# A change to a kernel

A Trainium2 kernel in raw Bass. Each change is traced through the code before it is run; then its result is given, and at the end why.

## The inputs

From the reference program:

~~~python
kernel_name = 'mk_adaln_d1_jaxref_r4_26d60f'
~~~

The reference program's inputs, by name, type and shape:

~~~text
L0_attn_X: float32 [2, 1024, 512]
L0_attn_W_in: float32 [512, 1536]
L0_attn_b_in: float32 [1536]
L0_attn_W_out: float32 [512, 512]
L0_attn_b_out: float32 [512]
L0_attn_gamma: float32 [512]
L0_attn_beta: float32 [512]
L0_ffn_gate_w: float32 [512, 8]
L0_ffn_w_gate: float32 [8, 512, 352]
L0_ffn_w_up: float32 [8, 512, 352]
L0_ffn_w_down: float32 [8, 352, 512]
L0_ffn_sw_gate: float32 [512, 704]
L0_ffn_sw_up: float32 [512, 704]
L0_ffn_sw_down: float32 [704, 512]
L0_c: float32 [2, 512]
L0_wmod: float32 [512, 3072]
~~~

## The kernel

This version passes the check below. Parts that the changes do not touch are left out, as marked.

~~~python
import numpy as np
import concourse.bass as bass
from concourse import mybir
from contextlib import ExitStack
F32, F32R, I32 = mybir.dt.float32, mybir.dt.float32r, mybir.dt.int32
ALU, ACT, AX = mybir.AluOpType, mybir.ActivationFunctionType, mybir.AxisListType
P = 128
B, S, D = 2, 1024, 512
T = B * S
NT = T // P
GT = 4
GN = GT * P
NG = T // GN
DC = D // P
ROT = D // 2
EPS = 1e-5
E, H, HS = 8, 352, 704
SM = [min(P, HS - P * m) for m in range(-(-HS // P))]
RM = [min(P, H - P * m) for m in range(-(-H // P))]
NS, NR = len(SM), len(RM)
# ... lines 21 to 23 left out
COLS = ROUNDS * E * CT
# ... lines 25 to 27 left out
MOD = ["sa", "ca", "ga", "sb", "cb", "gb"]
WEIGHTS = ["sa", "ca", "K", "V", "ga", "sb", "cb", "gb", "Q", "O"]
PIECES = [(w, h) for w in WEIGHTS for h in range(2)]
PIECES += [(w, k) for k in range(DC) for w in ("sgate", "sup")]
PIECES += [("sdown", k) for k in range(NS // 2)]
# ... lines 33 to 35 left out
def build(nc, X, W_in, b_in, W_out, b_out, gamma, beta, gate_w, w_gate, w_up, w_down,
# ... lines 37 to 45 left out
    with ctx:
        ctx.enter_context(nc.allow_non_contiguous_dma(reason="vectors of a few hundred values"))
        def sem(name):
            return ctx.enter_context(nc.semaphore(name))
        def region(stack):
            return lambda name, shape, dt=F32: stack.enter_context(nc.sbuf_tensor(name, shape, dt))
        sb = region(ctx)
# ... lines 53 to 61 left out
        xt = sb("xt", [P, NG, 2, DC, GN], F32R)
        with ExitStack() as a1_phase:
# ... lines 64 to 67 left out
            sq = al("sq", [P, 2, GN])
        with ExitStack() as r_phase:
            ew1 = region(r_phase)("ew1", [P, 2, EW], F32R)
        sgu = sb("sgu", [P, 2, DC, 2 * HS], F32R)
        UP_LAST, UP_COL = HS, HS + SM[-1]
        bc_s = sb("bc_s", [P, B, D])
        bc_c = sb("bc_c", [P, B, D])
        bc_ga = sb("bc_ga", [P, B, D])
        bc_gb = sb("bc_gb", [P, B, D])
        bout, mabs = bc_gb[:, 0, :], bc_gb[0:B, 1, :]
        ident = sb("ident", [P, P])
        ones = sb("ones", [P, P])
        upper = sb("upper", [P, P])
        nhalf = sb("nhalf", [P, 2 * GT])
        cT = sb("cT", [P, DC, B])
        scT = sb("scT", [P, DC, B])
        gb_col = sb("gb_col", [P, 2, DC])
        b_col = sb("b_col", [P, 3, DC])
        a_part = sb("a_part", [P, NG, DC])
        a_col = sb("a_col", [P, B, 2, DC])
        st6 = sb("st6", [P, GT, 6])
        mv = sb("mv", [P, GT, 2])
        ve = sb("ve", [P, GT])
        rs = sb("rs", [P, GT])
# ... lines 92 to 98 stand in the diff
        gi = sb("gi", [P, 2, CT], I32)
        si = sb("si", [P, 2, CT], I32)
        wc = sb("wc", [P, 2, 2, CT])
        begin = sb("begin", [P, 5])
        with ExitStack() as a_phase:
            al = region(a_phase)
            with ExitStack() as a1_phase:
                al1 = region(a1_phase)
                rows1 = al1("rows1", [P, GT, D])
                rk = al1("rk", [P, 2, GN])
                rv = al1("rv", [P, 2, GN])
            wq = al("wq", [P, 2, DC, D], F32R)
            with ExitStack() as a1_phase:
                al1 = region(a1_phase)
                xn = al1("xn", [P, GT, D])
                hb = al1("hb", [P, 2, D])
                v12 = al1("v12", [P, 2, GN])
            wo = al("wo", [P, 2, DC, D], F32R)
# ... lines 117 to 123 left out
            tmp = al("tmp", [P, DC, GN])
# ... lines 125 to 127 left out
        with ExitStack() as s_phase:
# ... lines 129 to 135 left out
            sd = al("sd", [P, 2, NS, D], F32R)
            gtS = al("gtS", [P, 2, NS, GN], F32R)
            xrow = al("xrow", [P, 2, D])
            srow = al("srow", [P, 2, D])
            with ExitStack() as routing:
                al2 = region(routing)
                iota8 = al2("iota8", [P, NT, E])
                sc = al2("sc", [P, NT, E])
                eq = al2("eq", [P, NT, E])
                oh = al2("oh", [P, 2, NT, E])
                both = al2("both", [P, NT, E])
                within = al2("within", [P, NT, E])
                upto = al2("upto", [P, 3, NT, E])
                mx = al2("mx", [P, 2, NT, 1])
                wt = al2("wt", [P, 2, NT, 1])
                ix = al2("ix", [P, 2, NT, 1])
                rr = al2("rr", [P, 2, NT, 1])
                rd = al2("rd", [P, 2, NT, 1])
                qq = al2("qq", [P, 2, NT, 1])
                sl = al2("sl", [P, 2, NT, 1])
                sidx = al2("sidx", [P, 2 * NT], I32)
                rec = al2("rec", [P, 2, NT, 2], I32)
            ewst = al("ewst", [P, 2, NR * D])
            tab = al("tab", [P, TCOLS, 2], I32)
            w01 = al("w01", [P, 2, TCOLS])
            gidx = al("gidx", [P, TCOLS], I32)
        gbuf = [a[:, 0, :] for a in (bc_s, bc_c, bc_ga)]
        a1_rows = (rows, rows1)
        ygate = bc_gb
# ... lines 165 to 171 stand in the diff
            return bank[Q_BANKS[(DC * (g + 2) + 1 + k) % 3] if k < 2 else Y_BANKS[k]]
        def s_down_bank(t):
            return bank[(6, 7, 0)[t % 3] if t < NT - GT else (6, 7)[t % 2]]
        consts = sem("consts")
        small_in, bias_in, table_in = sem("small_in"), sem("bias_in"), sem("table_in")
        c_in = sem("c_in")
        sc_ready = sem("sc_ready")
        early_in = [sem(f"early_in{i}") for i in range(EARLY)]
        piece_in = [sem(f"piece_in{i}") for i in range(2)]
        mod_mm, mod_row, mod_out = sem("mod_mm"), sem("mod_row"), sem("mod_out")
        first_mm, first_read = sem("first_mm"), sem("first_read")
        bc_in = [sem(f"bc_in{i}") for i in range(len(MODS))]
        bout_in = sem("bout_in")
        hi_done, lo_done = sem("hi_done"), sem("lo_done")
        x_in = [sem(f"x_in{j}") for j in range(2 * GT)]
        dve_step, pool_step = sem("dve_step"), sem("pool_step")
        ve_ready, rs_ready = sem("ve_ready"), sem("rs_ready")
        h_ready, h_read, base_ready = sem("h_ready"), sem("h_read"), sem("base_ready")
        base_out = [sem(f"base_out{j}") for j in range(2 * GT)]
        xn_ready, t_mm, t_hi, t_lo = sem("xn_ready"), sem("t_mm"), sem("t_hi"), sem("t_lo")
        kv_mm, kv_copied, sq_ready, sq_mm = sem("kv_mm"), sem("kv_copied"), sem("sq_ready"), sem("sq_mm")
        v_turned, prod, nrm_ready, w_ready = sem("v_turned"), sem("prod"), sem("nrm_ready"), sem("w_ready")
        w_mm, a_done, a_ready = sem("w_mm"), sem("a_done"), sem("a_ready")
        q_mm, qa_hi, qa_lo, y_mm = sem("q_mm"), sem("qa_hi"), sem("qa_lo"), sem("y_mm")
        base_in = [sem(f"base_in{j}") for j in range(GT)]
        x2_ready, h2_half, h2_ready = sem("x2_ready"), sem("h2_half"), sem("h2_ready")
# ... lines 198 to 203 stand in the diff
        both_ready, rank_mm, rank_read = sem("both_ready"), sem("rank_mm"), sem("rank_read")
        slots_ready, loops_ready, cols_ready = sem("slots_ready"), sem("loops_ready"), sem("cols_ready")
        s_gu_mm, s_silu, s_mul, s_hi, s_lo = sem("s_gu_mm"), sem("s_silu"), sem("s_mul"), sem("s_hi"), sem("s_lo")
        s_down_mm, s_row = sem("s_down_mm"), sem("s_row")
        x2_in = [sem(f"x2_in{i}") for i in range(2)]
        s_out = [sem(f"s_out{i}") for i in range(2)]
        ew_in = [sem(f"ew_in{q}") for q in range(3)]
        ew_hi, ew_lo = sem("ew_hi"), sem("ew_lo")
        gi_ready, si_ready, picked_in = sem("gi_ready"), sem("si_ready"), sem("picked_in")
        wc_ready, gs_ready, gsel_ready = sem("wc_ready"), sem("gs_ready"), sem("gsel_ready")
        rt_mm, rt_hi, rt_lo = sem("rt_mm"), sem("rt_hi"), sem("rt_lo")
        gu_mm, r_silu, r_mul, r_hi, r_lo = sem("gu_mm"), sem("r_silu"), sem("r_mul"), sem("r_hi"), sem("r_lo")
        down_mm, y_ready, y_out, added = sem("down_mm"), sem("y_ready"), sem("y_out"), sem("added")
        ew, ht = (ew0, ew1), (ht0, ht1)
        EW_AT = {0: 0, 1: 1, 3: 2}
        ROWS_AT = [(), (0, 1), (), (2, 3), (), (4,)]
        GB_AT = [(), (), (0,), (), (1, 2), (3,), (4,)]
# ... lines 221 to 255 left out
        def _(sp):
# ... lines 257 to 290 left out
            def load_x(t):
# ... lines 292 to 294 left out
                sp.dma_start(a1_rows[g % 2][:, t % GT, :], tile_rows(X, t)).then_inc(x_in[slot], 16)
# ... lines 296 to 303 left out
            def spread_mod(i):
# ... lines 305 to 307 left out
                dst = {"ga": bc_ga, "sb": bc_s, "cb": bc_c, "gb": bc_gb}[w]
                if w in ("sb", "cb"):
# ... lines 310 to 314 left out
            for b in range(B):
                sp.dma_start(cT[:, :, b], c[b, :].rearrange("(k p) -> p k", p=P)).then_inc(c_in, 16)
            for n in range(4):
                load_piece(n)
            for t in range(GT):
                load_x(t)
            for n in range(4, EARLY):
                load_piece(n)
            sp.dma_start(gb_col[:, 0, :], gamma.rearrange("(k p) -> p k", p=P)).then_inc(small_in, 16)
            sp.dma_start(gb_col[:, 1, :], beta.rearrange("(k p) -> p k", p=P)).then_inc(small_in, 16)
            load_piece(8)
            load_piece(9)
            sp.dma_start(bout, b_out.partition_broadcast(P)).then_inc(bout_in, 16)
            for i, part in enumerate((1, 2, 0)):
                seg = b_in[part * D:(part + 1) * D]
                sp.dma_start(b_col[:, i, 0:2], seg[0:ROT].rearrange("(p k) -> p k", k=2)).then_inc(bias_in, 16)
                sp.dma_start(b_col[:, i, 2:4], seg[ROT:D].rearrange("(k p) -> p k", p=P)).then_inc(bias_in, 16)
            for t in range(GT, 2 * GT):
# ... lines 333 to 339 stand in the diff
            load_piece(11)
            for t in range(GT):
                store_base(t)
                load_x(2 * GT + t)
            store_mod(3)
            load_piece(12)
            load_piece(13)
            for t in range(GT, 2 * GT):
                store_base(t)
                load_x(2 * GT + t)
            store_mod(4)
            load_piece(14)
            load_piece(15)
            for t in range(2 * GT, NT):
                store_base(t)
            store_mod(5)
            load_piece(16)
            load_piece(17)
# ... lines 358 to 373 left out
            for g in range(NG):
# ... lines 375 to 386 left out
                if g == 0:
                    sp.dma_start(out[T:T + CAP, :], X[0:CAP, :]).then_inc(pad_in, 16)
# ... lines 389 to 402 left out
            def load_expert(w, par, pieces=range(3)):
                e = w % E if isinstance(w, int) else sp.snap(w % E)
# ... lines 405 to 424 left out
            sp.wait_ge(lg_mm, NG)
# ... lines 426 to 430 left out
                    sp.dma_start(tab[:, 0:COLS, :], slot_d.rearrange("(p c) two -> p c two", p=P)).then_inc(tab_in, 16)
                    sp.wait_ge(lo_done, len(SPLITS))
                    load_expert(0, 0, (0, 1))
                if t == 3 * GT:
                    load_expert(0, 0, (2,))
                store_s(t)
            sp.wait_ge(loops_ready, 1)
            n = nc.sync.value_load(loops[0:1, 0:1], min_val=E // 2, max_val=ROUNDS * E // 2)
            with sp.Fori(0, n) as i:
                for par in range(2):
                    load_expert(2 * i + par + 1, 1 - par)
        @block.gpsimd
        def _(pool):
            steps = [0]
            def link(ins):
                steps[0] += 1
                ins.then_inc(pool_step, 1)
# ... lines 448 to 453 stand in the diff
            pool.affine_select(out=ident[:, :], in_=ident[:, :], compare_op=ALU.not_equal, fill=1.0,
                               base=0, pattern=[[-1, P]], channel_multiplier=1).then_inc(consts, 1)
            pool.wait_ge(consts, 3)
            pool.affine_select(out=upper[:, :], in_=ones[:, :], compare_op=ALU.is_gt, fill=0.0,
                               base=0, pattern=[[1, P]], channel_multiplier=-1).then_inc(consts, 1)
            def norm_power(n):
                pool.wait_ge(ve_ready, n + 1)
                pool.tensor_tensor(rs[:, :], ve[:, :], nhalf[:, 0:GT], ALU.pow).then_inc(rs_ready, 1)
            def hb_slot(g, j):
                return (rv if g == 0 and j >= 2 else hb)[:, j % 2, :]
            def add_bias(g, j):
                pool.wait_ge(h_ready, GT * g + j + 1)
                if g:
                    pool.wait_ge(base_ready, GT * g + j - 1)
                pool.tensor_tensor(hb_slot(g, j), hx[:, j, :], bout, ALU.add).then_inc(h_read, 1)
            def finish_base(g, j):
                row = a1_rows[g % 2][:, j, :]
                pool.wait_ge(h_read, GT * g + j + 1)
                link(pool.tensor_tensor(hb_slot(g, j), hb_slot(g, j), bc_ga[:, g // (NG // B), :], ALU.mult))
                pool.tensor_tensor(row, row, hb_slot(g, j), ALU.add).then_inc(base_ready, 1)
# ... lines 474 to 486 left out
            def turn_v(g):
# ... lines 488 to 496 left out
                link(pool.tensor_tensor(odd, even, odd, ALU.add))
# ... lines 498 to 520 left out
            pool.wait_ge(table_in, 16 * 3)
# ... lines 522 to 532 left out
            for g in range(NG):
                norm_power(2 * NG + g)
                for j in range(GT):
                    pool.wait_ge(h2_half, GT * g + j + 1)
                    pool.tensor_tensor(hx[:, j, :], hx[:, j, :], bc_s[:, g // 2, :], ALU.add).then_inc(h2_ready, 1)
# ... lines 538 to 543 left out
            pool.iota(iota8[:, :, :], pattern=[[0, NT], [1, E]], base=-E, channel_multiplier=0,
# ... lines 545 to 561 left out
            def scatter(u, par):
                pool.tensor_copy(si[:, par, :], tab[:, bass.ds(u * CT, CT), 0]).then_inc(si_ready, 1)
                pool.wait_ge(si_ready, u + 1)
                for j in range(CT):
                    pool.wait_ge(y_ready, CT * u + j + 1 + 1)
                    pool.nop(nofuse=True)
                    pool.indirect_dma_start(out=out, out_offset=bass.IndirectOffsetOnAxis(ap=si[:, par, j:j + 1], axis=0),
                                            in_=y[:, j, :], in_offset=None, compute_op=ALU.add).then_inc(y_out, 16)
# ... lines 570 to 572 left out
            pool.wait_ge(s_gu_mm, NS * NG)
# ... lines 574 to 581 left out
            n = nc.gpsimd.value_load(loops[0:1, 0:1], min_val=E // 2, max_val=ROUNDS * E // 2)
# ... lines 583 to 587 left out
        def _(act):
            def split_hi(n):
                w, h = PIECES[n]
                arrived(act, n)
                for dst, src in split_views(n, 0):
                    last = nc.scalar.activation(dst, src, ACT.Copy)
                last.then_inc(hi_done, 1)
            def transposed(g):
                for k in range(DC):
# ... lines 597 to 600 left out
                    src = bank[T_BANKS[k % 2]][:, :]
# ... lines 602 to 605 left out
            def copy_kv(g, n):
# ... lines 607 to 614 left out
                src = bank[KV_BANKS[n % 4]][:, :]
# ... lines 616 to 618 left out
                nc.scalar.activation(sq[:, n % 2, :], src, ACT.Square, bias=bias).then_inc(sq_ready, 1)
            act.wait_ge(c_in, 16 * B)
            nc.scalar.activation(scT[:, :, :], cT[:, :, :], ACT.Silu).then_inc(sc_ready, 1)
            for n in range(4, 8):
                split_hi(n)
            act.wait_ge(small_in, 16 * 2)
            transposed(0)
            act.wait_ge(bias_in, 16 * 6)
            for g in range(NG):
                for n in range(7):
                    copy_kv(g, n)
                if g + 1 < NG:
                    transposed(g + 1)
                else:
                    for j in range(GT):
                        act.wait_ge(base_out[GT + j], 16 * NG // 2)
                    split_hi(16)
                    split_hi(17)
                copy_kv(g, 7)
# ... lines 638 to 643 stand in the diff
                for m in range(DC):
                    act.wait_ge(q_mm, DC * g + m + 1)
                    if g == 0:
                        act.wait_ge(t_lo, NT)
                        act.wait_ge(a_done, NT)
# ... lines 649 to 660 stand in the diff
                    act.wait_ge(t2_mm, n + 1)
                    src = t2_bank(g, k)[:, :]
                    if k == 0:
                        act.wait_ge(qa_lo, DC * (g + 1))
                    nc.scalar.activation(tmp[:, k, :], src, ACT.Copy)
                    nc.scalar.activation(xt[:, g, 0, k, :], src, ACT.Copy).then_inc(t2_hi, 1)
            def s_silu_of(g, m):
                n = NS * g + m
                r = SM[m]
                act.wait_ge(s_gu_mm, n + 1)
                if n >= 3:
                    act.wait_ge(s_lo, n - 2)
                nc.scalar.activation(gbuf[n % 3][0:r, :], bank[GATE_BANKS[m % 2]][0:r, :], ACT.Silu).then_inc(s_silu, 1)
            def s_hi_of(g, m):
                n = NS * g + m
                r = SM[m]
                act.wait_ge(s_mul, n + 1)
                if g:
                    act.wait_ge(s_down_mm, GT * g)
                nc.scalar.activation(gtS[0:r, 0, m, :], gbuf[n % 3][0:r, :], ACT.Copy).then_inc(s_hi, 1)
# ... lines 681 to 690 stand in the diff
                        split_hi(25 + m)
                s_hi_of(g, NS - 1)
            def expert_hi(w, par, q):
                lo, hi = EW_PART[q]
                slot = (par + q) % 2
                act.wait_ge(ew_in[q], (16 if q < 2 else 32) * (w + 1))
                if not isinstance(w, int):
                    act.wait_ge(down_mm, CT * (w - 1) + 1)
                if q < 2:
                    nc.scalar.activation(ew[par][:, 0, lo:hi], ewst[:, slot, 0:hi - lo], ACT.Copy).then_inc(ew_hi, 1)
                    return
                full = H // P * D
                nc.scalar.activation(ew[par][:, 0, lo:lo + full], ewst[:, slot, 0:full], ACT.Copy)
                nc.scalar.activation(ew[par][0:RM[-1], 0, lo + full:hi], ewst[0:RM[-1], slot, full:NR * D], ACT.Copy)\
                    .then_inc(ew_hi, 1)
            def picked_hi(w, par, steps):
                for s in steps:
                    act.wait_ge(rt_mm, CT * w + s + 1)
                    src = bank[RT_BANKS[(par + s) % 2]]
                    if s < DC:
                        nc.scalar.activation(ht[par][:, 0, s, 0:GN], src[:, :], ACT.Copy).then_inc(rt_hi, 1)
                    else:
                        nc.scalar.activation(ht[par][:, 0, :, GN:CAP], src[:, :].rearrange("p (k t) -> p k t", k=DC),
                                             ACT.Copy).then_inc(rt_hi, 1)
            def select_gb(u, par, j):
# ... lines 716 to 718 left out
                nc.scalar.activation(gsel[:, j, :], bc_gb[:, 1, :], ACT.Copy, scale=wc[:, par, 1, j:j + 1])\
                    .then_inc(gs_ready, 1)
            def r_silu_of(u, par, c):
# ... lines 722 to 725 left out
                nc.scalar.activation(gbuf[c % 3][0:r, 0:HALF], bank[GATE_BANKS[c % 2]][0:r, 0:HALF], ACT.Silu)\
                    .then_inc(r_silu, 1)
            def r_hi_of(u, par, c):
# ... lines 729 to 733 left out
                nc.scalar.activation(gtR[0:r, 0, m, half * HALF:(half + 1) * HALF], gbuf[c % 3][0:r, 0:HALF],
                                     ACT.Copy)\
# ... lines 736 to 759 left out
            n = nc.scalar.value_load(loops[0:1, 0:1], min_val=E // 2, max_val=ROUNDS * E // 2)
# ... lines 761 to 779 left out
        def _(dve):
            steps = [0]
            def link(ins):
                steps[0] += 1
                ins.then_inc(dve_step, 1)
                dve.wait_ge(dve_step, steps[0])
# ... lines 786 to 793 left out
            def mod_vector(i):
                w = MODS[i]
                row = mrow[:, :]
                src = bank[W_BANK][0:B, :]
# ... lines 798 to 800 left out
                if w == "sb":
# ... lines 802 to 804 left out
                else:
# ... lines 806 to 809 left out
                    dve.scalar_tensor_tensor(row, row, -1.0, mabs, ALU.add, ALU.mult)\
# ... lines 811 to 826 left out
            def first_norm(g):
# ... lines 828 to 841 left out
                for j in range(GT):
                    dve.tensor_tensor(hx[:, j, :], hx[:, j, :], bc_s[:, b, :], ALU.add).then_inc(h_ready, 1)
# ... lines 844 to 856 left out
            def turn_k(g):
# ... lines 858 to 864 left out
                link(dve.tensor_tensor(odd, even, odd, ALU.add))
# ... lines 866 to 873 left out
            def sum_products(g):
                dve.wait_ge(w_mm, g + 1)
                dve.wait_ge(prod, DC * (g + 1))
                for m in range(DC):
                    weighted = kv_slot(g, 0, m)
                    dve.tensor_tensor_reduce(out=weighted, in0=weighted,
                                             in1=bank[W_BANK][:, :], scale=1.0, scalar=0.0, op0=ALU.mult,
                                             op1=ALU.add, accum_out=a_part[:, g, m:m + 1]).then_inc(a_done, 1)
            def finish_a(b):
                n = NG // B
                dve.wait_ge(a_done, DC * n * (b + 1))
                link(dve.tensor_tensor(a_col[:, b, 0, :], a_part[:, n * b, :], a_part[:, n * b + 1, :], ALU.add))
                link(dve.tensor_scalar(a_col[:, b, 0, :], a_col[:, b, 0, :], 0.5, 0.5, ALU.mult, ALU.add))
                dve.tensor_tensor(a_col[:, b, 1, :], a_col[:, b, 0, :], b_col[:, 2, :], ALU.mult).then_inc(a_ready, 1)
            def first_vectors(b):
                dve.wait_ge(first_mm, 2 * b + 1)
                dve.tensor_copy(bc_s[:, b, :], bank[FIRST_BANKS[2 * b]][:, :]).then_inc(first_read, 1)
                dve.wait_ge(first_mm, 2 * b + 2)
                dve.tensor_scalar_add(bc_c[:, b, :], bank[FIRST_BANKS[2 * b + 1]][:, :], 1.0).then_inc(first_read, 1)
            x_statistics(0)
            first_vectors(0)
            first_norm(0)
            first_vectors(1)
            second_norm(0)
            x_statistics(1)
            transposed_lo(0)
# ... lines 900 to 905 stand in the diff
                if g + 1 < NG:
                    first_norm(g + 1)
                if g:
                    sum_products(g - 1)
                if g == 2:
                    finish_a(0)
                turn_k(g)
                if g + 1 < NG:
                    second_norm(g + 1)
                product(g, 0)
                product(g, 1)
                product(g, 2)
                if g + 1 < NG:
                    transposed_lo(g + 1)
                else:
                    split_lo(16)
                    split_lo(17)
# ... lines 923 to 926 left out
                dve.tensor_copy(nrm[:, :, :], bank[NORM_BANK][:, 0:2 * GT].rearrange("p (t k) -> p t k", k=2))\
# ... lines 928 to 934 left out
            def qa_lo_parts(g):
                for m in range(DC):
                    dve.wait_ge(qa_hi, DC * g + m + 1)
                    dve.tensor_tensor(qa[:, 1, m, :], tmp[:, m, :], qa[:, 0, m, :].bitcast(F32), ALU.subtract)\
                        .then_inc(qa_lo, 1)
            def residual(g):
                for j in range(GT):
                    t = GT * g + j
                    dve.wait_ge(y_mm, t + 1)
                    link(dve.tensor_tensor(ygate[:, j % 2, :], bank[Y_BANKS[t % GT]][:, :], bc_ga[:, g // (NG // B), :],
                                           ALU.mult))
                    dve.wait_ge(base_in[j], 16 * (g + 1))
                    dve.tensor_tensor(rows[:, j, :], rows[:, j, :], ygate[:, j % 2, :], ALU.add).then_inc(x2_ready, 1)
# ... lines 948 to 961 left out
            def transposed2_lo(g):
                for k in range(DC):
                    dve.wait_ge(t2_hi, DC * g + k + 1)
                    dve.tensor_tensor(xt[:, g, 1, k, :], tmp[:, k, :], xt[:, g, 0, k, :].bitcast(F32),
                                      ALU.subtract).then_inc(t2_lo, 1)
            def s_mul_of(g, m):
                n = NS * g + m
                r = SM[m]
                dve.wait_ge(s_silu, n + 1)
                up = bank[GATE_BANKS[m % 2]][r:P, :] if r == P // 2 else bank[UP_BANKS[m % 2]][0:r, :]
                dve.tensor_tensor(gbuf[n % 3][0:r, :], gbuf[n % 3][0:r, :], up, ALU.mult)\
                    .then_inc(s_mul, 1)
            def s_lo_of(g, m):
                n = NS * g + m
# ... lines 976 to 979 left out
            def shared(g):
                for m in range(NS):
                    if g == 0 and m == 4:
                        transposed2_lo(NG - 1)
                    s_mul_of(g, m)
                    if m:
                        s_lo_of(g, m - 1)
                    if g == 0 and m >= 3:
                        split_lo(25 + m)
                s_lo_of(g, NS - 1)
            def shared_rows(g, tiles=range(GT)):
                b = g // (NG // B)
                for j in tiles:
                    t = GT * g + j
                    dve.wait_ge(s_down_mm, t + 1)
                    link(dve.tensor_tensor(srow[:, t % 2, :], s_down_bank(t)[:, :], bc_gb[:, b, :], ALU.mult))
                    dve.wait_ge(x2_in[t % 2], 16 * (t // 2 + 1))
                    dve.tensor_tensor(xrow[:, t % 2, :], xrow[:, t % 2, :], srow[:, t % 2, :], ALU.add).then_inc(s_row, 1)
            full_e = [P, NT, E]
            def gate_scores():
                dve.wait_ge(lg_mm, NG)
                link(dve.tensor_copy(lg[:, :, :], bank[LG_BANK][:, 0:NT * E].rearrange("p (t e) -> p t e", e=E)))
                link(dve.tensor_reduce(mx[:, 0, :, 0], lg[:, :, :], AX.X, ALU.max))
                dve.tensor_tensor(sc[:, :, :], lg[:, :, :], mx[:, 0, :, :].to_broadcast(full_e), ALU.subtract)\
                    .then_inc(lg_ready, 1)
            def highest_score():
                dve.wait_ge(exp_ready, 1)
                dve.wait_ge(tab_ready, 1)
                link(dve.tensor_reduce(mx[:, 0, :, 0], sc[:, :, :], AX.X, ALU.add))
                link(dve.reciprocal(mx[:, 1, :, 0], mx[:, 0, :, 0]))
                link(dve.tensor_tensor(sc[:, :, :], sc[:, :, :], mx[:, 1, :, :].to_broadcast(full_e), ALU.mult))
                top(0)
                link(dve.scalar_tensor_tensor(sc[:, :, :], oh[:, 0, :, :], -2.0, sc[:, :, :], ALU.mult, ALU.add))
            def second_score():
                top(1)
                dve.tensor_tensor(both[:, :, :], oh[:, 0, :, :], oh[:, 1, :, :], ALU.add).then_inc(both_ready, 1)
            def top(k):
                link(dve.tensor_reduce(wt[:, k, :, 0], sc[:, :, :], AX.X, ALU.max))
                link(dve.tensor_tensor(eq[:, :, :], sc[:, :, :], wt[:, k, :, :].to_broadcast(full_e), ALU.is_equal))
                link(dve.tensor_tensor(eq[:, :, :], eq[:, :, :], iota8[:, :, :], ALU.mult))
                link(dve.tensor_reduce(ix[:, k, :, 0], eq[:, :, :], AX.X, ALU.min))
                link(dve.tensor_tensor(oh[:, k, :, :], iota8[:, :, :], ix[:, k, :, :].to_broadcast(full_e), ALU.is_equal))
            def slots():
                dve.wait_ge(rank_mm, 1)
                src = bank[LG_BANK][:, NT * E:3 * NT * E].rearrange("p (i t e) -> p i t e", i=2, e=E)
# ... lines 1025 to 1029 left out
                while step < NT:
                    dve.tensor_copy(upto[:, 3 - at, 0:step, :], upto[:, at, 0:step, :])
                    link(dve.tensor_tensor(upto[:, 3 - at, step:NT, :], upto[:, at, step:NT, :],
                                           upto[:, at, 0:NT - step, :], ALU.add))
                    at, step = 3 - at, 2 * step
                link(dve.tensor_reduce(cntf[:, 0:1], upto[:, at, NT - 1, :], AX.X, ALU.max))
                link(dve.tensor_single_scalar(cntf[:, 1:2], cntf[:, 0:1], float(CAP), ALU.is_gt))
                for r in range(2, ROUNDS):
                    link(dve.scalar_tensor_tensor(cntf[:, 1:2], cntf[:, 0:1], float(CAP * r), cntf[:, 1:2], ALU.is_gt, ALU.add))
                link(dve.tensor_scalar(cntf[:, 1:2], cntf[:, 1:2], E / 2, E / 2, ALU.mult, ALU.add))
                dve.tensor_copy(loops[:, :], cntf[:, 1:2]).then_inc(loops_ready, 1)
                link(dve.tensor_tensor(upto[:, 0, :, :], upto[:, at, :, :], upto[:, 0, :, :], ALU.subtract))
                link(dve.tensor_tensor(within[:, :, :], within[:, :, :], upto[:, 0, :, :], ALU.add))
                for k in range(2):
                    link(dve.tensor_tensor(upto[:, 1 + k, :, :], oh[:, k, :, :], within[:, :, :], ALU.mult))
                    link(dve.tensor_reduce(rr[:, k, :, 0], upto[:, 1 + k, :, :], AX.X, ALU.add))
# ... lines 1046 to 1048 left out
                for r in range(2, ROUNDS):
                    link(dve.scalar_tensor_tensor(flat(rd), flat(rr), float(CAP * r), flat(rd), ALU.is_ge, ALU.add))
                link(dve.scalar_tensor_tensor(flat(rr), flat(rd), -float(CAP), flat(rr), ALU.mult, ALU.add))
                link(dve.tensor_single_scalar(flat(qq), flat(rr), float(P), ALU.is_ge))
                for r in range(2, CT):
                    link(dve.scalar_tensor_tensor(flat(qq), flat(rr), float(P * r), flat(qq), ALU.is_ge, ALU.add))
                link(dve.scalar_tensor_tensor(flat(rr), flat(qq), -float(P), flat(rr), ALU.mult, ALU.add))
                link(dve.tensor_scalar(flat(sl), flat(ix), float(CT), float(E * CT), ALU.mult, ALU.add))
                link(dve.scalar_tensor_tensor(flat(sl), flat(rd), float(E * CT), flat(sl), ALU.mult, ALU.add))
                link(dve.tensor_tensor(flat(sl), flat(sl), flat(qq), ALU.add))
                link(dve.scalar_tensor_tensor(flat(sl), flat(rr), float(COLS), flat(sl), ALU.mult, ALU.add))
# ... lines 1060 to 1080 left out
            def picked_lo(w, par, steps):
                for s in steps:
                    dve.wait_ge(rt_hi, CT * w + s + 1)
                    src = bank[RT_BANKS[(par + s) % 2]][:, :]
# ... lines 1085 to 1090 left out
            def select_gb(u, par, j):
                dve.wait_ge(gs_ready, CT * u + j + 1)
                dve.scalar_tensor_tensor(gsel[:, j, :], bc_gb[:, 0, :], wc[:, par, 0, j:j + 1], gsel[:, j, :],
                                         ALU.mult, ALU.add).then_inc(gsel_ready, 1)
            def r_mul_of(u, c):
# ... lines 1096 to 1098 left out
                dve.tensor_tensor(gbuf[c % 3][0:r, 0:HALF], gbuf[c % 3][0:r, 0:HALF], bank[UP_BANKS[c % 2]][0:r, 0:HALF], ALU.mult)\
# ... lines 1100 to 1106 left out
            def expert_rows(u, j, par):
# ... lines 1108 to 1111 left out
                dve.tensor_tensor(y[:, j, :], bank[DOWN_BANKS[(par + j) % 2]][:, :], gsel[:, j, :], ALU.mult)\
# ... lines 1113 to 1148 left out
            n = nc.vector.value_load(loops[0:1, 0:1], min_val=E // 2, max_val=ROUNDS * E // 2)
# ... lines 1150 to 1170 left out
        def _(pe):
# ... lines 1172 to 1175 left out
            def spread_matmul(b, i):
                for h in range(2):
                    n = PIECES.index((MODS[i], h))
                    arrived(pe, n)
                    for k in range(2):
                        last = nc.tensor.matmul(bank[FIRST_BANKS[2 * b + i]][:, :],
# ... lines 1182 to 1185 left out
            def mod_matmul(i):
# ... lines 1187 to 1191 left out
                for h in range(2):
                    n = PIECES.index((w, h))
                    arrived(pe, n)
                    for k in range(2):
                        last = nc.tensor.matmul(bank[W_BANK][0:B, :], scT[:, 2 * h + k, :], piece_slot(n)[:, k * D:(k + 1) * D],
                                                start=h + k == 0, stop=h + k == 2)
                    last.then_inc(mod_mm, 1)
            def transposes(g, chunks=range(DC)):
                pe.wait_ge(xn_ready, GT * (g + 1))
                for k in chunks:
# ... lines 1202 to 1204 left out
                    for j in range(GT):
                        last = nc.tensor.transpose(bank[T_BANKS[k % 2]][:, j * P:(j + 1) * P],
                                                   xn[:, j, k * P:(k + 1) * P], ident[:, :])
                    last.then_inc(t_mm, 1)
            def kv_matmul(g, n):
# ... lines 1210 to 1213 left out
                for k in range(DC):
                    if n == 0:
                        pe.wait_ge(t_lo, DC * g + k + 1)
                    last = product3(bank[KV_BANKS[n % 4]][:, :],
# ... lines 1218 to 1220 left out
            def square_sums(g, n):
# ... lines 1222 to 1225 left out
                for j in range(GT):
                    last = nc.tensor.matmul(bank[NORM_BANK][:, 2 * j + i:2 * j + i + 1], sq[:, n % 2, j * P:(j + 1) * P],
# ... lines 1228 to 1230 left out
            def spread_weights(g):
# ... lines 1232 to 1235 left out
                for j in range(GT):
                    last = nc.tensor.matmul(bank[W_BANK][:, j * P:(j + 1) * P], wtok[:, j:j + 1].to_broadcast([P, P]),
                                            ident[:, :], start=True, stop=True)
                last.then_inc(w_mm, 1)
            def q_matmul(g, chunks=range(DC)):
                for m in chunks:
                    n = DC * g + m
                    if n >= 3:
                        pe.wait_ge(qa_hi, n - 2)
                    for k in range(DC):
                        last = product3(bank[Q_BANKS[n % 3]][:, :], [wq[:, s, k, m * P:(m + 1) * P] for s in range(2)],
                                        [xt[:, g, s, k, :] for s in range(2)], k == 0, k == DC - 1)
                    last.then_inc(q_mm, 1)
            pe.wait_ge(consts, 4)
# ... lines 1250 to 1257 left out
            for g in range(NG):
# ... lines 1259 to 1270 left out
                if g == NG - 1:
                    pe.wait_ge(lo_done, 6)
                    pe.wait_ge(sq_ready, 8 * NG)
                    q_matmul(0, range(3))
                square_sums(g, 7)
            spread_weights(NG - 1)
            q_matmul(0, range(3, DC))
            pe.wait_ge(lo_done, 8)
            def shared_gate_up(g, chunks=range(NS)):
                for m in chunks:
                    n, r = NS * g + m, SM[m]
                    if g == 0:
                        pe.wait_ge(t2_hi, (DC * (NG - 1) - 2 if m == 0 else DC * (NG - 1)) if m < NS - 1 else DC * NG)
                    if n >= 2:
                        pe.wait_ge(s_mul, n - 1)
                    if r == P // 2:
                        for k in range(DC):
                            last = product3(bank[GATE_BANKS[m % 2]][:, :], [sgu[:, s, k, m * P:UP_COL] for s in range(2)],
                                            [xt[:, g, s, k, :] for s in range(2)], k == 0, k == DC - 1)
                        last.then_inc(s_gu_mm, 1)
                        continue
                    for i, to in enumerate((GATE_BANKS, UP_BANKS)):
                        for k in range(DC):
                            last = product3(bank[to[m % 2]][0:r, :], [sgu[:, s, k, i * UP_COL + m * P:i * UP_COL + m * P + r]
                                                                for s in range(2)],
                                            [xt[:, g, s, k, :] for s in range(2)], k == 0, k == DC - 1)
                    last.then_inc(s_gu_mm, 1)
            def shared_down(g, pairs=range(GT // 2)):
                for pair in pairs:
                    for chunks in (range(NS - 1), range(NS - 1, NS)):
                        for j in (2 * pair, 2 * pair + 1):
                            t = GT * g + j
                            if chunks[0] == 0 and t >= 3:
                                pe.wait_ge(s_row, t - 2 if t < NT - GT else t - 1)
                            for m in chunks:
                                if j == 0 or m == NS - 1:
                                    pe.wait_ge(s_lo, NS * g + m + 1)
                                r = SM[m]
                                last = product3(s_down_bank(t)[:, :],
                                                [gtS[0:r, s, m, j * P:(j + 1) * P] for s in range(2)],
                                                [sd[0:r, s, m, :] for s in range(2)], m == 0, m == NS - 1)
                            if chunks[0]:
                                last.then_inc(s_down_mm, 1)
            def turn_rows(w, par, steps):
                for s in steps:
# ... lines 1316 to 1319 left out
                    for i in range(DC):
                        j, k = (i, s) if s < DC else (DC, i)
                        last = nc.tensor.transpose(bank[RT_BANKS[(par + s) % 2]][:, i * P:(i + 1) * P],
                                                   picked[:, j, k * P:(k + 1) * P], ident[:, :])
                    last.then_inc(rt_mm, 1)
            def expert_gate_up(u, par):
                for c in range(2 * NR):
# ... lines 1327 to 1332 left out
                    for i, to in enumerate((GATE_BANKS, UP_BANKS)):
                        for k in range(DC):
                            col = (i * DC + k) * H + m * P
                            last = product3(bank[to[c % 2]][0:r, 0:HALF], [ew[par][:, s, col:col + r] for s in range(2)],
# ... lines 1337 to 1339 left out
            def expert_down(u, par):
                pe.wait_ge(ew_lo, 3 * u + 3)
                for j in range(CT):
                    if j == 0:
                        pe.wait_ge(r_lo, 2 * NR * u + NR + 1)
                    if j == 2:
                        pe.wait_ge(r_lo, 2 * NR * (u + 1) + 1)
                    pe.wait_ge(y_ready, CT * u + max(j - 1, 0) + 1)
                    for m in range(NR):
                        r, col = RM[m], 2 * DC * H + m * D
                        last = product3(bank[DOWN_BANKS[(par + j) % 2]][:, :],
                                        [gtR[0:r, s, m, j * P:(j + 1) * P] for s in range(2)],
                                        [ew[par][0:r, s, col:col + D] for s in range(2)], m == 0, m == NR - 1)
                    last.then_inc(down_mm, 1)
            def y_matmul(g):
                for pair in range(GT // 2):
                    for chunks in (range(DC - 1), range(DC - 1, DC)):
                        for j in (2 * pair, 2 * pair + 1):
                            t = GT * g + j
                            if chunks[0] == 0 and t >= GT:
# ... lines 1360 to 1365 stand in the diff
                                last = product3(bank[Y_BANKS[t % GT]][:, :], [qa[:, s, m, j * P:(j + 1) * P] for s in range(2)],
                                                [wo[:, s, m, :] for s in range(2)], m == 0, m == DC - 1)
                            if chunks[0]:
                                last.then_inc(y_mm, 1)
            def transposes2(g):
                pe.wait_ge(h2_ready, GT * (g + 1))
                for k in range(DC):
                    if k >= 2 and g + 1 < NG:
                        pe.wait_ge(x2_ready, GT * (g + 1) + k + 1)
                    if g + 1 == NG:
                        pe.wait_ge(x2_ready, NT)
                        if k == DC - 1:
                            pe.wait_ge(s_mul, 4)
                    for j in range(GT):
# ... lines 1380 to 1392 stand in the diff
                if g:
                    transposes2(g - 1)
                if g + 1 < NG:
                    q_matmul(g + 1, (0,))
                else:
# ... lines 1398 to 1409 stand in the diff
                if g:
                    if g == NG - 1:
                        pe.wait_ge(t2_lo, NT)
                    shared_gate_up(g)
                if g == 1:
                    pe.wait_ge(both_ready, 1)
                    for i, lhs in enumerate((upper, ones)):
                        last = nc.tensor.matmul(bank[LG_BANK][:, (1 + i) * NT * E:(2 + i) * NT * E], lhs[:, :],
                                                both[:, :, :].rearrange("p t e -> p (t e)"), start=True, stop=True)
                    last.then_inc(rank_mm, 1)
                if g + 1 < NG:
                    shared_down(g)
            shared_down(NG - 1, (0,))
            pe.wait_ge(rank_read, 1)
            turn_rows(0, 0, range(CT))
            shared_down(NG - 1, (1,))
            pe.wait_ge(loops_ready, 1)
            n = nc.tensor.value_load(loops[0:1, 0:1], min_val=E // 2, max_val=ROUNDS * E // 2)
# ... lines 1428 to 1457 left out
~~~

## The check

Each version is built for the chip and then run in the instruction-level simulator with its race detector on. The run must end, and the outputs must be finite and agree with the reference within bounds. A version can fail by a data race, a semaphore race, a deadlock, NaN or inf, wrong values, a read of memory that it has not written, or a refusal by the build. The simulator fills memory that was never written with NaN and refuses most reads of bytes that still belong to an earlier tile. The race detector takes semaphore waits and drains, with what follows from them, as order. Queue order serves between TensorE's matmuls and transposes, except in the row-tile case below; on another engine it does not order a compute instruction's write after an earlier compute instruction's read, whatever the distance. It also counts as data races, when nothing orders them, two engines on one PSUM bank and 32-partition quadrant, reads included; two matmuls from different row tiles of one tiling mode into one bank and quadrant; and two Pool instructions in which different Q7 cores both read or both write the same 16 partitions, the cores being counted from each operand's start partition. A wait on an engine's compute instruction covers its earlier compute instructions. Most reads of SBUF or PSUM bytes last written under another tensor's name are refused, padding included.

## Change 1, to the kernel above

~~~diff
--- before.py
+++ after.py
@@ -92,7 +92,8 @@
         nrm = sb("nrm", [P, GT, 2])
         rnm = sb("rnm", [P, GT, 2])
         wtok = sb("wtok", [P, GT])
-        gw = sb("gw", [P, DC, E])
+        gw = sb("gw", [P, DC, P // DC])
+        pick = sb("pick", [P, E])
         lg = sb("lg", [P, NT, E])
         cntf = sb("cntf", [P, 2])
         loops = sb("loops", [P, 1], I32)
@@ -165,7 +166,7 @@
         bank = [ctx.enter_context(nc.psum_tensor(f"bank{i}", [P, GN], F32)) for i in range(8)]
         T_BANKS, KV_BANKS, NORM_BANK, W_BANK = (0, 1), (2, 3, 4, 5), 6, 7
         GATE_BANKS, UP_BANKS, DOWN_BANKS, RT_BANKS = (2, 4), (3, 5), (6, 7), (0, 1)
-        Q_BANKS, Y_BANKS, LG_BANK, FIRST_BANKS = (2, 3, 4), (6, 7, 0, 5), 1, (2, 3, 4, 5)
+        Q_BANKS, Y_BANKS, LG_BANK, PART_BANK, FIRST_BANKS = (2, 3, 4), (6, 7, 0, 5), 1, 0, (2, 3, 4, 5)
         def t2_bank(g, k):
             if g == NG - 1:
                 return bank[Y_BANKS[k]]
@@ -198,6 +199,7 @@
         x2_out = [sem(f"x2_out{j}") for j in range(GT)]
         h2_out = [sem(f"h2_out{j}") for j in range(GT)]
         t2_mm, t2_hi, t2_lo, lg_mm = sem("t2_mm"), sem("t2_hi"), sem("t2_lo"), sem("lg_mm")
+        parts_mm, parts_read, pick_ready = sem("parts_mm"), sem("parts_read"), sem("pick_ready")
         slot0_out, slot_out, tab_in = sem("slot0_out"), sem("slot_out"), sem("tab_in")
         pad_in, tab_ready = sem("pad_in"), sem("tab_ready")
         lg_ready, exp_ready = sem("lg_ready"), sem("exp_ready")
@@ -333,7 +335,8 @@
                 load_x(t)
             sp.dma_start(cos[:, :], cos_t).then_inc(table_in, 16)
             sp.dma_start(sin[:, :], sin_t).then_inc(table_in, 16)
-            sp.dma_start(gw[:, :, :], gate_w.rearrange("(k p) e -> p k e", p=P)).then_inc(table_in, 16)
+            sp.wait_ge(consts, 1)
+            sp.dma_start(gw[:, :, 0:E], gate_w.rearrange("(k p) e -> p k e", p=P)).then_inc(table_in, 16)
             store_mod(2)
             spread_mod(2)
             load_piece(10)
@@ -448,6 +451,7 @@
                 pool.wait_ge(pool_step, steps[0])
             for i, begun in enumerate((added, y_ready, down_mm, r_lo, r_mul)):
                 pool.memset(begin[:, i:i + 1], 0.0).then_inc(begun, 1)
+            pool.memset(gw[:, :, :], 0.0)
             pool.memset(ones[:, :], 1.0).then_inc(consts, 1)
             pool.memset(nhalf[:, :], -0.5).then_inc(consts, 1)
             link(pool.memset(ident[:, :], 0.0))
@@ -638,6 +642,11 @@
             act.wait_ge(base_ready, NT)
             split_hi(18)
             split_hi(19)
+            def read_parts(g):
+                act.wait_ge(parts_mm, g + 1)
+                if g >= 2:
+                    act.wait_ge(lg_mm, g - 1)
+                nc.scalar.activation(sq[:, g % 2, :], bank[PART_BANK][:, :], ACT.Copy).then_inc(parts_read, 1)
             def scaled_q(g):
                 b = g // 2
                 act.wait_ge(a_ready, b + 1)
@@ -649,12 +658,14 @@
                     else:
                         act.wait_ge(y_mm, GT * g)
                     if g >= 2:
-                        act.wait_ge(lg_mm, g - 1)
+                        act.wait_ge(parts_mm, g - 1)
                         act.wait_ge(t2_lo, DC * (g - 1))
                     src = bank[Q_BANKS[(DC * g + m) % 3]][:, :]
                     col = dict(bias=a_col[:, b, 1, m:m + 1], scale=a_col[:, b, 0, m:m + 1])
                     nc.scalar.activation(tmp[:, m, :], src, ACT.Identity, **col)
                     nc.scalar.activation(qa[:, 0, m, :], src, ACT.Identity, **col).then_inc(qa_hi, 1)
+                    if g >= 2 and m == 0:
+                        read_parts(g - 2)
             def transposed2(g):
                 for k in range(DC):
                     n = DC * g + k
@@ -681,10 +692,12 @@
             def shared(g):
                 for m in range(NS):
                     if g == 0 and m == 4:
-                        act.wait_ge(lg_mm, NG - 1)
+                        act.wait_ge(parts_mm, NG - 1)
                         act.wait_ge(t2_lo, DC * (NG - 1))
                         transposed2(NG - 1)
                     s_silu_of(g, m)
+                    if g == 0 and m in (0, 4):
+                        read_parts(NG - 2 + m // 4)
                     if m:
                         s_hi_of(g, m - 1)
                     if g == 0 and m >= 3:
@@ -900,6 +913,9 @@
             mod_vector(2)
             dve.wait_ge(lo_done, 4)
             dve.wait_ge(table_in, 16 * 3)
+            dve.wait_ge(consts, 4)
+            dve.tensor_reduce(pick[:, :], ident[:, :].rearrange("p (k e) -> p e k", k=DC)[:, 0:E, :], AX.X, ALU.add)\
+                .then_inc(pick_ready, 1)
             for g in range(NG):
                 if 0 < g < NG - 1:
                     x_statistics(g + 1)
@@ -1360,6 +1376,8 @@
                                 pe.wait_ge(x2_ready, t - GT + 1)
                             if chunks[0] == 0 and g >= 2 and j >= 2:
                                 pe.wait_ge(t2_hi, DC * (g - 2) + j + 1)
+                            if chunks[0] == 0 and g >= 2 and Y_BANKS[j] == PART_BANK:
+                                pe.wait_ge(parts_read, g - 1)
                             for m in chunks:
                                 if j == 0 or m == DC - 1:
                                     pe.wait_ge(qa_lo, DC * g + m + 1)
@@ -1380,13 +1398,19 @@
                         last = nc.tensor.transpose(t2_bank(g, k)[:, j * P:(j + 1) * P],
                                                    hx[:, j, k * P:(k + 1) * P], ident[:, :])
                     last.then_inc(t2_mm, 1)
+            def logit_parts(g):
+                pe.wait_ge(t2_hi, DC * (g + 1))
+                w = P // DC
+                for k in range(DC):
+                    last = nc.tensor.matmul(bank[PART_BANK][k * w:(k + 1) * w, :], gw[:, k, :], tmp[:, k, :],
+                                            start=True, stop=True)
+                last.then_inc(parts_mm, 1)
             def gate_logits(g):
-                pe.wait_ge(t2_hi, DC * (g + 1))
+                pe.wait_ge(parts_read, g + 1)
                 for j in range(GT):
                     t = GT * g + j
-                    for k in range(DC):
-                        last = nc.tensor.matmul(bank[LG_BANK][:, t * E:(t + 1) * E], tmp[:, k, j * P:(j + 1) * P],
-                                                gw[:, k, :], start=k == 0, stop=k == DC - 1)
+                    last = nc.tensor.matmul(bank[LG_BANK][:, t * E:(t + 1) * E], sq[:, g % 2, j * P:(j + 1) * P],
+                                            pick[:, :], start=True, stop=True)
                 last.then_inc(lg_mm, 1)
             for g in range(NG):
                 y_matmul(g)
@@ -1398,12 +1422,20 @@
                     pe.wait_ge(lo_done, SPLITS.index(("sup", DC - 1)) + 1)
                     shared_gate_up(0, (0,))
                 if g:
+                    logit_parts(g - 1)
+                if g + 1 < NG:
+                    q_matmul(g + 1, range(1, 2))
+                else:
+                    shared_gate_up(0, (1,))
+                if g:
                     gate_logits(g - 1)
                 if g + 1 < NG:
-                    q_matmul(g + 1, range(1, DC))
-            shared_gate_up(0, range(1, 4))
+                    q_matmul(g + 1, range(2, DC))
+            shared_gate_up(0, range(2, 4))
             transposes2(NG - 1)
-            shared_gate_up(0, range(4, NS))
+            shared_gate_up(0, range(4, 5))
+            logit_parts(NG - 1)
+            shared_gate_up(0, range(5, NS))
             gate_logits(NG - 1)
             pe.wait_ge(lo_done, len(SPLITS))
             for g in range(NG):
~~~

### Trace

1. Hunks in order.
- `gw` grows from [P,4,8] to [P,4,32]; `pick` [P,8] is new (about 416 B more in all).
- `PART_BANK` = bank 0.
- Semaphores `parts_mm`, `parts_read`, `pick_ready`.
- SP waits `consts` 1 before filling `gw[:, :, 0:E]`.
- Pool memsets all of `gw`.
- ACT `read_parts(g)` copies bank 0 into `sq[:, g % 2, :]`.
- `scaled_q` waits `parts_mm` instead of `lg_mm` and calls `read_parts(g - 2)`.
- ACT `shared` waits `parts_mm` 3 and calls `read_parts(2)` and `read_parts(3)`.
- DVE builds `pick` from `ident`.
- `y_matmul` waits `parts_read` where its bank is 0.
- PE gets `logit_parts`; `gate_logits` now reads `sq` and `pick`.
- The PE loop and `shared_gate_up(0, ...)` are split around these calls.

2. Arithmetic. `logit_parts` puts `gw[:, k, :]`.T @ `tmp[:, k, :]` into partitions 32k..32k+31 of bank 0, shape [32,512]. Rows 8..31 of each quadrant come from zeroed columns of `gw`. `pick[p,e]` sums `ident[p, 32k+e]` over k, so it is 1 where p mod 32 = e. Then `sq`.T @ `pick` sums the four parts, giving the old logits.

3. Legality. Output starts are 0, 32, 64 and 96, which are column tiles, and the contraction covers all 128 rows, so no two row tiles meet in a bank. The Trainium skill's PSUM page says `first_mm` clears by bank and written quadrant, so four `start=True` matmuls in four quadrants keep each other's data. ACT reads PSUM and writes fp32 SBUF, which is allowed.

4. Is `gw` written twice without order? Pool memsets `gw`, then memset `ones` increments `consts`. SP waits `consts` 1, and a wait on an engine's compute instruction covers its earlier compute instructions. The first increment can only be from `ones`, or from a later Pool instruction. Closed. DVE waits `consts` 4 before reading `ident`. PE reads `pick` after `parts_read`, hence after `t2_lo`-ordered ACT work: `scaled_q(2)` waits `t2_lo` 4, a later DVE instruction than the reduce. Closed even without a printed wait on `pick_ready`.

5. Bank 0, g=1 on PE. `y_matmul(1)` j=2 writes bank 0. `transposes2(0)` at k=2 waits `x2_ready` 7, so DVE has read that tile, and then writes bank 0 itself. `logit_parts(0)` waits `t2_hi` 4, so ACT has read it. `y_matmul(2)` j=2 waits `parts_read` 1. For g=3, `transposes2(3)` uses bank 0 and `logit_parts(3)` waits `t2_hi` 16. `shared_down` comes after `gate_logits(3)`, which waits `parts_read` 4. No conflict here.

6. Deadlock? `gate_logits(0)` at PE g=1 needs `read_parts(0)`, inside `scaled_q(2)` m=0. That needs `q_mm` 9 (from `q_matmul(2, (0,))`, issued earlier), `y_mm` 8 (done), `parts_mm` 1 (done) and `t2_lo` 4. For g=3, `gate_logits(2)` needs `read_parts(2)`, after `s_silu_of(0,0)`, whose `s_gu_mm` 1 is from `shared_gate_up(0, (0,))`, already issued. `gate_logits(3)` needs `read_parts(3)`, after `s_silu_of(0,4)`, and chunk 4 is issued before it. No cycle in the printed lines.

7. Overwriting `tmp`: `scaled_q(g)` waits `parts_mm` g-1, which covers the new last PE reader of `tmp`. `sq` slot reuse: `read_parts(2)` waits `lg_mm` 1, `read_parts(3)` waits `lg_mm` 2. Both slots are guarded against their own earlier readers.

8. Where does `sq` live? It is made inside `with ExitStack() as a1_phase:` right after `xt`, and that stack closes there. Then `ew1` is made and closed, and `sgu` is taken with `sb`. So `sgu` begins where the a1 region began. `sgu` is 2·4·1408·4 = 45056 B per partition; `ew1` lies within it. Is `sq` inside those 45056 B, or past them?

9. The other tensors of that region are in left-out lines. What follows `sgu` is `bc_s`, written by `first_vectors(0)` and read by `first_norm` while `sq` is in use by `copy_kv`. If the region extended past 45056 B, its end would share bytes with `bc_s`, `bc_c` and so on, live over the same period. As the earlier version passes, the region, whose last tensor is `sq` (4096 B), must end within `sgu`. The other overlays fit the same stack reading: `rows1`+`rk`+`rv` = 8192+4096+4096 = 16384 = `wq`, and `xn`+`hb`+`v12` = 16384 = `wo`. So `sq` lies within `sgu`.

10. When is `sgu` live? Pieces 20 to 27 are `sgate` and `sup`. PE at g=3 waits `lo_done` up to `("sup", DC - 1)`, then reads `sgu` in `shared_gate_up(0, (0,))`, and goes on reading it through `shared_gate_up(3)`. Before the change, `sq` was last read by `square_sums(NG-1, 7)`, before the group loop of Q. Now `read_parts` writes `sq` during that live time.

11. Follow g=3. All of `sgu` is split before chunk 0. `logit_parts(2)` gives `parts_mm` 3. ACT runs `s_silu_of(0,0)` and then `read_parts(2)`, writing `sq[:, 0, :]`: 2048 B of `sgu` on every partition. `gate_logits(2)` waits `parts_read` 3 and reads it. Then `shared_gate_up(0, range(2, 4))`, the later chunks, and groups 1 to 3 read all columns of `sgu` for both splits. Nothing rewrites `sgu`. Whatever offset `sq` has in it, those reads hit bytes last written as `sq`, which is refused.

12. Could a race come first? `shared_gate_up(0, (1,))` runs beside `read_parts(2)` with no wait between them, so if chunk 1's columns fall in slot 0 this is also a race. Were the unseen region to hold 8192 B besides two 16384 B weights, `sq` would be at 40960, and slot 0 would be lo, k=3, columns 384..895. Chunk 1 reads 128..255 and 896..1023, which miss it; chunk 3 reads 384..511 and hits it, after the ordered wait. At offset 32768, chunk 1 would hit. The splits of pieces 20 to 27 against `read_parts(0)` and `read_parts(1)` are in left-out lines.

13. Weighing. Arithmetic, bank 0 and the waits hold. The reuse of `sq` over live `sgu` is a fault on every schedule: a read of `sgu` finds `sq`'s bytes. A data race on the same bytes is possible first, depending on the hidden offset and split order. The forecast is a refused read of another tensor's data, with a race as the runner-up.

Verdict before the run: it reads memory that it has not written, or goes out of bounds (chance of passing: 6 in 100).

### Result

The version read memory that it had not written, or went out of bounds.

~~~text
RuntimeError: Attempt to read data for sbuf tensor sgu (id: 17) accessed memory that's potentially conflicting with
  - sq (line 51, 
~~~

## Trying a fix

Steps 8 to 11 found this fault: the message's `sgu` (id: 17) is the tensor read, and `sq` (line 51, where the text is cut) holds the bytes. The partial sums need storage free of `sgu`; `tmp[:, DC - 1, :]` is free between its last readers and its next write.

~~~diff
--- before.py
+++ after.py
@@ -645,7 +645,6 @@
             def read_parts(g):
                 act.wait_ge(parts_mm, g + 1)
-                if g >= 2:
-                    act.wait_ge(lg_mm, g - 1)
-                nc.scalar.activation(sq[:, g % 2, :], bank[PART_BANK][:, :], ACT.Copy).then_inc(parts_read, 1)
+                act.wait_ge(t2_lo, DC * (g + 1))
+                nc.scalar.activation(tmp[:, DC - 1, :], bank[PART_BANK][:, :], ACT.Copy).then_inc(parts_read, 1)
             def scaled_q(g):
                 b = g // 2
@@ -659,5 +658,5 @@
                         act.wait_ge(y_mm, GT * g)
                     if g >= 2:
-                        act.wait_ge(parts_mm, g - 1)
+                        act.wait_ge(parts_mm if m < DC - 1 else lg_mm, g - 1)
                         act.wait_ge(t2_lo, DC * (g - 1))
                     src = bank[Q_BANKS[(DC * g + m) % 3]][:, :]
@@ -693,5 +692,5 @@
                 for m in range(NS):
                     if g == 0 and m == 4:
-                        act.wait_ge(parts_mm, NG - 1)
+                        act.wait_ge(lg_mm, NG - 1)
                         act.wait_ge(t2_lo, DC * (NG - 1))
                         transposed2(NG - 1)
@@ -1410,5 +1409,5 @@
                 for j in range(GT):
                     t = GT * g + j
-                    last = nc.tensor.matmul(bank[LG_BANK][:, t * E:(t + 1) * E], sq[:, g % 2, j * P:(j + 1) * P],
+                    last = nc.tensor.matmul(bank[LG_BANK][:, t * E:(t + 1) * E], tmp[:, DC - 1, j * P:(j + 1) * P],
                                             pick[:, :], start=True, stop=True)
                 last.then_inc(lg_mm, 1)
~~~

No `sgu` byte is written as `sq` any more, and no space is added. `parts_mm` and `t2_lo` free the last chunk of `tmp`; `lg_mm` guards its next write, which follows `gate_logits` on PE already, so no cycle arises. The kernel before the change kept `tmp` live until `lg_mm` reached 4, so overlays should allow this. The remaining risk is a second fault that the first refusal hid. Chance of passing: 85 in 100.

The patched version passed the check.

The run confirms that `tmp[:, DC - 1, :]` can hold the parts while `sgu` is live; no chip ran the patched version. It is a cure: the copy writes no `sgu` byte. `copy_kv` still writes `sq`, as in the kernel that passed, so the sentence that no `sgu` byte is written as `sq` any more holds only for the late writes of `read_parts`. It gives up the two `sq` slots and lets `read_parts` wait for `t2_lo`. By PE order and the `q_mm` and `t2_mm` waits, the two `lg_mm` waits repeat existing order. No run tested a hunk alone. The printed code shows no other late write to `sq`.

## Why change 1 failed

The rule, from the check, is that most reads of bytes last written under another tensor's name are refused. Before the change the last write to `sq` was in `copy_kv(NG-1, 7)` and its last read in `square_sums(NG-1, 7)`. That `sgu` took the shared bytes only after this is inferred from the pass of that version, since the lines that fill it are left out. By the code a chip would be harmed (not run): nothing reloads `sgu`, so the remaining gate and up matmuls would use partial logits as weights.

The trace in hindsight. Steps 8, 10 and 11 decided it, and they hold. Recounted: `sgu` 2·4·1408·4 = 45056 B, `sq` 4096 B, each overlay 16384 B; offset 40960 is lo, k=3, columns 384..895, and offset 32768 does reach chunk 1's columns.

Step 9 placed `sq` wholly inside `sgu` by inference from left-out lines; the message confirms only an overlap. As printed it names neither the write nor the instruction that read, so the order in step 11 comes from the code. Step 12's offsets are conjecture, and the race it raised as a second fault was not reported. The patched version has no such race, as its copy leaves `sq` alone. The patched version keeps `PART_BANK`, `parts_mm` and `parts_read`, and passes with them.

To carry over. When a change gives a scratch tensor a new, later use, find the stack it was allocated in and which tensor takes its bytes once that stack closes, then check whether that tensor is already filled and still to be read.
